# Counter offsets for the extra-window hand-offs and a peeled first trip in the node-update loops

A Trainium2 kernel in raw Bass, reviewed for correctness before it was run.

## The reference

~~~python
import numpy as np
import jax
import jax.numpy as jnp
def _softmax(x, axis=-1):
    return jax.nn.softmax(x, axis=axis)
def _gelu(x):
    return jax.nn.gelu(x, approximate=True)
def _silu(x):
    return jax.nn.silu(x)
def _sigmoid(x):
    return jax.nn.sigmoid(x)
def _layernorm(x, axis=-1, eps=1e-05):
    m = jnp.mean(x, axis=axis, keepdims=True)
    v = jnp.var(x, axis=axis, keepdims=True)
    return (x - m) / jnp.sqrt(v + eps)
def _scatter_add(tgt, idx, src, axis=0):
    return tgt.at[idx].add(src)
def _segment_sum(src, seg, n):
    return jax.ops.segment_sum(src, seg, n)
kernel_name = 'mk_gnn_resnorm_d1_gnn_r16_770e80'
def setup_inputs(seed: int=0):
    np.random.seed(seed)
    _w = jnp.asarray
    def _rec_inputs():
        import jax
        import jax.numpy as jnp
        _gk = jax.random.key(seed)
        x = 7.22e-05 + 1 * jax.random.normal(jax.random.fold_in(_gk, 1), (4096, 128), jnp.float32)
        _s = jax.random.randint(jax.random.fold_in(_gk, 2), (65536,), 0, 4096, jnp.int32)
        _d = jax.random.randint(jax.random.fold_in(_gk, 3), (65536,), 0, 4096, jnp.int32)
        _loop = jnp.arange(4096, dtype=jnp.int32)
        src = jnp.concatenate([_s, _d, _loop])
        dst = jnp.concatenate([_d, _s, _loop])
        _o = jnp.argsort(dst, stable=True)
        src = src[_o]
        dst = dst[_o]
        edge_attr_64 = -1.52775e-05 + 0.999936 * jax.random.normal(jax.random.fold_in(_gk, 11), (135168, 64), jnp.float32)
        return (x, src, dst, edge_attr_64)
    x, src, dst, edge_attr_64 = _rec_inputs()
    def _L0_gnn_setup():
        import jax, jax.numpy as jnp
        import numpy as np
        NUM_NODES = 128
        N = 4096
        E = 32768
        D = 128
        ED = 64
        H = 256
        M = 128
        U = 256
        def _mlp3(x, W1, b1, W2, b2, W3, b3):
            h = jax.nn.relu(x @ W1 + b1)
            h = jax.nn.relu(h @ W2 + b2)
            return h @ W3 + b3
        key = jax.random.key(seed)
        ks = jax.random.split(key, 16)
        s = 0.02
        inp = {'node_states': jax.random.normal(ks[0], (N, D), jnp.float32), 'edges': jax.random.normal(ks[1], (E, ED), jnp.float32), 'vertices': jax.random.randint(ks[2], (E, 2), 0, N, jnp.int32), 'mW1': jax.random.normal(ks[3], (2 * D + ED, H), jnp.float32) * s, 'mb1': jnp.zeros((H,), jnp.float32), 'mW2': jax.random.normal(ks[4], (H, H), jnp.float32) * s, 'mb2': jnp.zeros((H,), jnp.float32), 'mW3': jax.random.normal(ks[5], (H, M), jnp.float32) * s, 'mb3': jnp.zeros((M,), jnp.float32), 'uW1': jax.random.normal(ks[6], (D + M + D, U), jnp.float32) * s, 'ub1': jnp.zeros((U,), jnp.float32), 'uW2': jax.random.normal(ks[7], (U, U), jnp.float32) * s, 'ub2': jnp.zeros((U,), jnp.float32), 'uW3': jax.random.normal(ks[8], (U, D), jnp.float32) * s, 'ub3': jnp.zeros((D,), jnp.float32)}
        return inp
    _L0_gnn_all = _L0_gnn_setup()
    _L0_gnn_in = {k: v for k, v in _L0_gnn_all.items() if k in ('mW1', 'mb1', 'mW2', 'mb2', 'mW3', 'mb3', 'uW1', 'ub1', 'uW2', 'ub2', 'uW3', 'ub3')}
    del _L0_gnn_all
    return {'x': x, 'src': src, 'dst': dst, 'edge_attr_64': edge_attr_64, 'L0_gnn_mW1': _L0_gnn_in['mW1'], 'L0_gnn_mb1': _L0_gnn_in['mb1'], 'L0_gnn_mW2': _L0_gnn_in['mW2'], 'L0_gnn_mb2': _L0_gnn_in['mb2'], 'L0_gnn_mW3': _L0_gnn_in['mW3'], 'L0_gnn_mb3': _L0_gnn_in['mb3'], 'L0_gnn_uW1': _L0_gnn_in['uW1'], 'L0_gnn_ub1': _L0_gnn_in['ub1'], 'L0_gnn_uW2': _L0_gnn_in['uW2'], 'L0_gnn_ub2': _L0_gnn_in['ub2'], 'L0_gnn_uW3': _L0_gnn_in['uW3'], 'L0_gnn_ub3': _L0_gnn_in['ub3']}
def reference(x, src, dst, edge_attr_64, L0_gnn_mW1, L0_gnn_mb1, L0_gnn_mW2, L0_gnn_mb2, L0_gnn_mW3, L0_gnn_mb3, L0_gnn_uW1, L0_gnn_ub1, L0_gnn_uW2, L0_gnn_ub2, L0_gnn_uW3, L0_gnn_ub3):
    import jax
    import jax.numpy as jnp
    def _L0_gnn_ref(node_states, edges, vertices, mW1, mb1, mW2, mb2, mW3, mb3, uW1, ub1, uW2, ub2, uW3, ub3):
        import jax, jax.numpy as jnp
        import numpy as np
        NUM_NODES = 128
        N = 4096
        E = 32768
        D = 128
        ED = 64
        H = 256
        M = 128
        U = 256
        def _mlp3(x, W1, b1, W2, b2, W3, b3):
            h = jax.nn.relu(x @ W1 + b1)
            h = jax.nn.relu(h @ W2 + b2)
            return h @ W3 + b3
        nodes_i = node_states[vertices[:, 0]]
        nodes_j = node_states[vertices[:, 1]]
        messages = _mlp3(jnp.concatenate([nodes_i, nodes_j, edges], axis=1), mW1, mb1, mW2, mb2, mW3, mb3)
        summed = jax.ops.segment_sum(messages, vertices[:, 0], num_segments=N) + jax.ops.segment_sum(messages, vertices[:, 1], num_segments=N)
        paired = node_states.reshape(-1, 2, NUM_NODES, D)
        attention = jnp.concatenate([paired[:, 0] - paired[:, 1], paired[:, 1] - paired[:, 0]], axis=1).reshape(-1, D)
        upd_in = jnp.concatenate([node_states, summed, attention], axis=1)
        return _mlp3(upd_in, uW1, ub1, uW2, ub2, uW3, ub3)
    edge_index_t = jnp.stack([src, dst], axis=1)
    x = _layernorm(x + _L0_gnn_ref(x, edge_attr_64, edge_index_t, L0_gnn_mW1, L0_gnn_mb1, L0_gnn_mW2, L0_gnn_mb2, L0_gnn_mW3, L0_gnn_mb3, L0_gnn_uW1, L0_gnn_ub1, L0_gnn_uW2, L0_gnn_ub2, L0_gnn_uW3, L0_gnn_ub3), axis=-1)
    return x
_drawn_inputs = setup_inputs
def setup_inputs(seed=0):
    import zlib
    import numpy as np
    out = dict(_drawn_inputs(seed))
    spreads = {'L0_gnn_mb1': (0.0, 0.8),
     'L0_gnn_mb2': (0.0, 0.612),
     'L0_gnn_mb3': (0.0, 0.429),
     'L0_gnn_ub1': (0.0, 2.0),
     'L0_gnn_ub2': (0.0, 1.476),
     'L0_gnn_ub3': (0.0, 0.301)}
    factors = {'edge_attr_64': 8.0, 'L0_gnn_mW1': 8.0, 'L0_gnn_mW2': 5.611, 'L0_gnn_mW3': 2.772}
    for name, (base, spread) in spreads.items():
        noise = np.random.default_rng([zlib.crc32(name.encode()), seed]).standard_normal(out[name].shape)
        drawn = base * np.exp(spread * noise) if base else spread * noise
        out[name] = jnp.asarray(drawn.astype(out[name].dtype))
    for name, factor in factors.items():
        out[name] = (out[name] * factor).astype(out[name].dtype)
    return out
~~~

## The kernel before

This version passed the check below.

Parts that the change does not touch are left out, as marked.

~~~python
from contextlib import ExitStack
import concourse.bass as bass
from concourse import mybir
F32 = mybir.dt.float32
F32R = mybir.dt.float32r
I32 = mybir.dt.int32
I16 = mybir.dt.int16
U32 = mybir.dt.uint32
ALU = mybir.AluOpType
ACT = mybir.ActivationFunctionType
AX = mybir.AxisListType
P = 128
TILES = 4
CHUNK = TILES * P
EPS = 1e-5
def gnn_kernel(nc, x, src, dst, edge, mW1, mb1, mW2, mb2, mW3, mb3,
               uW1, ub1, uW2, ub2, uW3, ub3, out):
    N, D = x.shape
    E, ED = edge.shape
    H = mW2.shape[0]
    U = uW2.shape[0]
    NW = N // P
    NG = NW // TILES
    NQ = E // CHUNK
    NPAIR = E // (2 * P)
    NT = E // P
    R = max(r for r in range(2, P + 1, 2) if NPAIR % r == 0)
    G = NPAIR // R
    KH = H // P
    assert D == P and ED * 2 == P and H == 2 * P and U == 2 * P and NQ % 2 == 0 and NQ >= 6
    assert N % (2 * CHUNK) == 0
    p_table = nc.dram_tensor("p_table", (N, H), F32, kind="Internal").ap()
    rows16 = nc.dram_tensor("rows16", (2, E), I16, kind="Internal").ap()
    pair_stat = nc.dram_tensor("pair_stat", (2, NPAIR), F32, kind="Internal").ap()
    src_sum = [nc.dram_tensor(f"src_sum{t}", (N + P, D), F32, kind="Internal").ap() for t in range(TILES)]
    ctx = ExitStack()
    with ctx:
        def sb(name, shape, dt=F32):
            return ctx.enter_context(nc.sbuf_tensor(name, shape, dt))
        def sem(name):
            return ctx.enter_context(nc.semaphore(name))
# ... lines 42 to 73 left out
        def work(start, size, rows=P):
            assert start + size <= 15 * CHUNK
            return work_all[0:rows, start:start + size]
        h1 = work(0, 2 * CHUNK).rearrange("p (t f) -> p t f", t=TILES)
        h1T = work(2 * CHUNK, 2 * CHUNK).rearrange("p (k e) -> p k e", k=KH)
# ... lines 79 to 104 left out
        def bank(name):
            return ctx.enter_context(nc.psum_tensor(name, [P, CHUNK], F32))
# ... lines 107 to 166 left out
        xg_ready = sem("xg_ready")
        xg_used = sem("xg_used")
        xs_ready = sem("xs_ready")
        xs_summed = sem("xs_summed")
        xs_added = sem("xs_added")
        tabs_loaded = sem("tabs_loaded")
        x_group_ready = sem("x_group_ready")
        x_group_turned = sem("x_group_turned")
        update_xT_ready = sem("update_xT_ready")
        y_chain = sem("y_chain")
        u_chain = sem("u_chain")
        node_sum_ready = sem("node_sum_ready")
        node_sum_turned = sem("node_sum_turned")
        sumT_ready = sem("sumT_ready")
        att_ready = sem("att_ready")
        u1_pre = sem("u1_pre")
        u1_ready = sem("u1_ready")
        u2_pre = sem("u2_pre")
        u2_ready = sem("u2_ready")
        u3_pre = sem("u3_pre")
        var_ready = sem("var_ready")
        std_ready = sem("std_ready")
        y_ready = sem("y_ready")
        out_stored = sem("out_stored")
        tabs = p_rows.rearrange("p a t h -> p (a t h)").rearrange("p (k w f) -> p k w f", k=TILES, f=D)
        sum_01, sum_23 = msg, hot_dst_x
# ... lines 193 to 201 left out
        rstd = hot_dst[:, 0, 3, 0:TILES]
        NWEIGHT = 15
        x_v = x.rearrange("(w p) f -> p w f", p=P)
        e_v = edge.rearrange("(pr p s) f -> p pr s f", p=P, s=2)
        out_v = out.rearrange("(w p) f -> p w f", p=P)
        p_v = p_table.rearrange("(w p) f -> p w f", p=P)
        tab_v = [t[0:N, :].rearrange("(w p) f -> p w f", p=P) for t in src_sum]
        def rows_view(h, which):
            return rows[:, h, which, :].rearrange("p (pr j s) -> p pr s j", pr=2, s=2)
        def by_pair(tile):
            return tile.rearrange("p (pr s) j -> p pr s j", s=2)
        def tile_cols(table, q):
            cols = table[:, bass.ds(q * TILES, TILES)].rearrange("p (pr s) -> p pr s", s=2)
            return cols.unsqueeze(3).to_broadcast([P, 2, 2, P])
        def window(eng, q):
            return eng.value_load(meta[0:1, bass.ds(q, 1), 0:1].rearrange("a b c -> a (b c)"), min_val=0, max_val=NW - 1)
        def visits(eng, q):
            lo, hi = (eng.value_load(meta[0:1, bass.ds(q, 1), i:i + 1].rearrange("a b c -> a (b c)"),
                                     min_val=0, max_val=NQ * NW) for i in (1, 2))
            return lo, hi
        def extra_window(eng, w, k, lo):
            return nc.s_assert_within(eng.snap(w + 1 + k - lo), 0, NW - 1)
        block = ctx.enter_context(nc.Block())
        @block.sync
        def _(sp):
            sp.dma_start(idx_i[:, 0:G * 256].rearrange("r (g j) -> r g j", g=G),
                         src.rearrange("(g r j) -> r g j", r=R, j=256)).then_inc(idx_loaded, 16)
            sp.dma_start(idx_i[:, G * 256:].rearrange("r (g j) -> r g j", g=G),
                         dst.rearrange("(g r j) -> r g j", r=R, j=256)).then_inc(idx_loaded, 16)
# ... lines 231 to 262 left out
            def load_chunk(q, h, first):
                if not first:
                    sp.wait_ge(e_split_done, q - 1)
                sp.dma_start(e_raw[:, h, :, :].rearrange("p (pr s) f -> p pr (s f)", s=2),
                             e_v[:, bass.ds(q * 2, 2)].rearrange("p pr s f -> p pr (s f)")).then_inc(e_loaded[h], 16)
                if not first:
                    sp.wait_ge(hot_ready, q - 1)
                sp.dma_start(rows[:, h, :, :],
                             rows16[:, bass.ds(q * CHUNK, CHUNK)].unsqueeze(0).to_broadcast([P, 2, CHUNK])
                             ).then_inc(rows_loaded[h], 16)
            for h in range(2):
                load_chunk(h, h, True)
            with sp.Fori(0, NG // 2) as i:
                for h in range(2):
                    sp.wait_ge(pq_read, TILES * (2 * i + h + 1))
                    sp.dma_start(p_v[:, bass.ds((2 * i + h) * TILES, TILES), :], p_rows[:, h, :, :]).then_inc(p_stored[h], 16)
            with sp.Fori(1, NQ // 2) as b:
                for h in range(2):
                    load_chunk(2 * b + h, h, False)
# ... lines 282 to 287 left out
            def store_out(g):
                sp.wait_ge(y_ready, g + 1)
                sp.dma_start(out_v[:, bass.ds(g * TILES, TILES), :], y_norm).then_inc(out_stored, 16)
            load_tabs(0)
            with sp.Fori(0, NG - 1) as g:
                sp.wait_ge(node_sum_ready, g + 1)
                load_tabs(g + 1)
                store_out(g)
            store_out(NG - 1)
            sp.wait_ge(out_stored, 16 * NG)
        @block.gpsimd
        def _(pool):
# ... lines 300 to 306 left out
            def gather(q, h, first):
                if not first:
                    pool.wait_ge(h1_ready, 2 * q - 2)
                pool.wait_ge(gather_idx_ready, q + 1)
                pool.sem_inc(gather_turn, 1)
                for t in range(TILES):
                    pool.indirect_dma_start(
                        p_rows[:, h, t, :], None, p_table,
                        bass.IndirectOffsetOnAxis(ap=gather_idx[:, h, t:t + 1], axis=0)).then_inc(gathered[h], 16)
            def scatter(q, h):
# ... lines 317 to 319 left out
                pool.wait_ge(msg_sum_ready, q + 1)
                pool.sem_inc(scatter_turn, 1)
                for t in range(TILES):
                    pool.indirect_dma_start(
                        src_sum[t], bass.IndirectOffsetOnAxis(ap=scatter_idx[:, h, t:t + 1], axis=0),
                        msg_sum[:, h, t, :], None, compute_op=ALU.add).then_inc(scattered[t], 16)
            for h in range(2):
                pool.wait_ge(p_stored[h], 8 * NG)
            pool.wait_ge(tables_zeroed, 32 * TILES)
            gather(0, 0, True)
            gather(1, 1, True)
            gather(2, 0, False)
            gather(3, 1, False)
            scatter(0, 0)
            with pool.Fori(1, NQ // 2 - 1) as b:
                gather(2 * b + 2, 0, False)
                scatter(2 * b - 1, 1)
                gather(2 * b + 3, 1, False)
                scatter(2 * b, 0)
            scatter(NQ - 3, 1)
            scatter(NQ - 2, 0)
            scatter(NQ - 1, 1)
        @block.tensor
        def _(pe):
            pe.wait_ge(idx_cast, 1)
            pe.wait_ge(masks, 1)
            banks = [ps_m, ps_s]
            n = 0
            for a in range(2):
                for g in range(G):
                    for s in range(2):
                        if n >= 2:
                            pe.wait_ge(idxT_ready, n - 1)
                        by_tile = idx_f[:, a, g * 256:(g + 1) * 256].rearrange("r (j s) -> r s j", s=2)
                        pe.transpose(banks[n % 2][:, 0:R], by_tile[:, s, :], ident[0:R, 0:R]).then_inc(idx_turned, 1)
                        n += 1
            pe.wait_ge(x_loaded, 16)
            pe.wait_ge(weights_loaded, 16 * NWEIGHT)
            def turn_x(g):
# ... lines 359 to 363 left out
            turn_x(0)
            for g in range(NG):
                if g + 1 < NG:
                    turn_x(g + 1)
                pe.wait_ge(xT_ready, g + 1)
# ... lines 369 to 378 left out
            def turn_edges(q, first=False):
                pe.wait_ge(e_split_done, q + 1)
                if not first:
                    pe.wait_ge(eT_ready, q)
                for t in range(TILES):
                    last = pe.transpose(ps_e[:, t * P:(t + 1) * P], e_split[:, t, :], ident[:, :])
                last.then_inc(e_turned, 1)
            def layer1(q, first=False):
                w = window(pe, q)
                lo, hi = visits(pe, q)
                pe.wait_ge(eT_ready, q + 1)
                if not first:
                    pe.wait_ge(h1T_ready, 2 * q)
                for t in range(TILES):
                    at = ps_h1[t // 2][:, (t % 2) * H:(t % 2 + 1) * H]
                    for n, w1 in enumerate((w1c_hi, w1c_lo)):
                        pe.matmul(at, eT[:, t * P:(t + 1) * P], w1[:, :], start=(t % 2 == 0 and n == 0), stop=False,
                                  skip_group_check=True)
                pe.wait_ge(hot_gather_ready, q + 1)
# ... lines 398 to 403 left out
                last.then_inc(h1_pre, 1)
                with pe.If(lo < hi):
                    with pe.Fori(lo, hi) as k:
                        wx = extra_window(pe, w, k, lo)
                        pe.wait_ge(xg_ready, k + 1)
                        for t in range(TILES):
                            at = ps_h1[t // 2][:, (t % 2) * H:(t % 2 + 1) * H]
                            for table in (q_hi, q_lo):
                                last = pe.matmul(at, hot_gather_x[:, t, :],
                                                 table[:, bass.ds(wx, 1), :].rearrange("p a f -> p (a f)"),
                                                 start=False, stop=True, skip_group_check=True)
                        last.then_inc(xg_used, 1)
            def turn_h1(q):
                pe.wait_ge(h1_ready, 2 * q + 1)
# ... lines 418 to 426 left out
            def sum_messages(q, h, first):
                pe.wait_ge(msg_ready, q + 1)
                pe.wait_ge(hot_ready, q + 1)
                if not first:
                    pe.wait_ge(msg_sum_ready, q)
                for t in range(TILES):
                    last = pe.matmul(ps_s[:, t * D:(t + 1) * D], same_src[:, h, t, :], msg[:, t, :],
                                     start=True, stop=True)
                last.then_inc(src_summed, 1)
                if not first:
                    pe.wait_ge(acc_added, q)
                for t in range(TILES):
                    last = pe.matmul(ps_o[:, 0:D], hot_dst[:, h, t, :], msg[:, t, :],
                                     start=(t == 0), stop=(t == TILES - 1))
                last.then_inc(dst_summed, 1)
                lo, hi = visits(pe, q)
                with pe.If(lo < hi):
                    with pe.Fori(lo, hi) as k:
                        pe.wait_ge(xs_ready, k + 1)
                        pe.wait_ge(xs_added, k)
                        for t in range(TILES):
                            last = pe.matmul(ps_o[:, 2 * D:3 * D], hot_dst_x[:, t, :], msg[:, t, :],
                                             start=(t == 0), stop=(t == TILES - 1))
                        last.then_inc(xs_summed, 1)
            def layer2(q, first=False):
                for m in range(KH):
                    pe.wait_ge(h1T_ready, 2 * q + KH)
                    if not first:
                        pe.wait_ge(h2T_ready, 2 * q - 1 + m)
                    for k in range(KH):
                        last = pe.matmul(ps_h2[m][:, :], w2[:, k, m * P:(m + 1) * P], h1T[:, k, :],
                                         start=(k == 0), stop=(k == KH - 1))
                    last.then_inc(h2_pre, 1)
            def layer3(q, first=False):
                pe.wait_ge(h2T_ready, 2 * q + 2)
                if not first:
                    pe.wait_ge(msg_ready, q)
                for t in range(TILES):
                    for k in range(KH):
                        last = pe.matmul(ps_m[:, t * D:(t + 1) * D], h2T[:, k, t * P:(t + 1) * P], w3[:, k, :],
                                         start=(k == 0), stop=(k == KH - 1))
                last.then_inc(m_pre, 1)
            def step(q, h, last=False):
                turn_h1(q)
                if not last:
                    turn_edges(q + 1)
                if not (isinstance(q, int) and q == 0):
                    sum_messages(q - 1, 1 - h, isinstance(q, int) and q == 1)
                layer2(q, isinstance(q, int) and q == 0)
                if not last:
                    layer1(q + 1)
                layer3(q, isinstance(q, int) and q == 0)
            turn_edges(0, True)
            layer1(0, True)
            step(0, 0)
            step(1, 1)
            with pe.Fori(1, NQ // 2 - 1) as b:
                step(2 * b, 0)
                step(2 * b + 1, 1)
            step(NQ - 2, 0)
            step(NQ - 1, 1, last=True)
            sum_messages(NQ - 1, 1, False)
            pe.wait_ge(h1T_ready, 2 * NQ)
            pe.wait_ge(msg_sum_ready, NQ)
            pe.wait_ge(msg_ready, NQ)
            pe.wait_ge(acc_added, NQ)
            def update(g):
                pe.wait_ge(x_group_ready, g + 1)
                pe.wait_ge(update_xT_ready, g)
                for k in range(TILES):
                    last = pe.transpose(ps_e[:, k * P:(k + 1) * P], x_group[:, k, :], ident[:, :])
                last.then_inc(x_group_turned, 1)
                pe.wait_ge(node_sum_ready, g + 1)
                pe.wait_ge(sumT_ready, g)
                for k in range(TILES):
                    last = pe.transpose(ps_s[:, k * P:(k + 1) * P], node_sum[:, k, :], ident[:, :])
                last.then_inc(node_sum_turned, 1)
                pe.wait_ge(sumT_ready, g + 1)
                pe.wait_ge(att_ready, g + 1)
                pe.wait_ge(u1_ready, 2 * g)
                for m in range(2):
                    for k, part in enumerate((xT[:, 0, :], sumT, attT)):
                        last = pe.matmul(ps_h1[m][:, :], uw1[:, k, m * P:(m + 1) * P], part, start=(k == 0), stop=(k == 2))
                    last.then_inc(u1_pre, 1)
                pe.wait_ge(u1_ready, 2 * g + 2)
                pe.wait_ge(u2_ready, 2 * g)
                for m in range(2):
                    for k in range(2):
                        last = pe.matmul(ps_h2[m][:, :], uw2[:, k, m * P:(m + 1) * P], u1T[:, k, :], start=(k == 0), stop=(k == 1))
                    last.then_inc(u2_pre, 1)
                pe.wait_ge(u2_ready, 2 * g + 2)
                pe.wait_ge(y_ready, g)
                for t in range(TILES):
                    for k in range(2):
                        last = pe.matmul(ps_m[:, t * D:(t + 1) * D], u2T[:, k, t * P:(t + 1) * P], uw3[:, k, :],
                                         start=(k == 0), stop=(k == 1))
                last.then_inc(u3_pre, 1)
            with pe.Fori(0, NG) as g:
                update(g)
        @block.scalar
        def _(act):
            act.wait_ge(weights_loaded, 16 * NWEIGHT)
            act.activation(w1c_hi[:, :], w1c[:, :], ACT.Copy).then_inc(w1c_hi_done, 1)
            for g in range(NG):
                act.wait_ge(x_turned, g + 1)
                if g >= 2:
                    act.wait_ge(pq_done, TILES * (g - 1))
                act.activation(xT[:, g % 2, :], ps_h1[g % 2][:, :], ACT.Copy).then_inc(xT_ready, 1)
                for k in range(TILES):
                    w = g * TILES + k
                    act.wait_ge(pq_done, w + 1)
                    act.activation(q_hi[:, w, :], ps_h2[w % 2][:, H:2 * H], ACT.Copy).then_inc(q_hi_done, 1)
            def copy_eT(q, first=False):
                act.wait_ge(e_turned, q + 1)
                if not first:
                    act.wait_ge(h1_pre, q)
                act.activation(eT[:, :], ps_e[:, :], ACT.Copy).then_inc(eT_ready, 1)
            def relu_h1(q, first=False):
                for k in range(KH):
                    act.wait_ge(h1_turned, 2 * q + k + 1)
                    if not first and k == 0:
                        act.wait_ge(h2_pre, 2 * q)
                    act.activation(h1T[:, k, :], ps_h1[k][:, :], ACT.Relu).then_inc(h1T_ready, 1)
            def relu_h2(q, first=False):
                for m in range(KH):
                    act.wait_ge(h2_pre, 2 * q + m + 1)
                    if not first and m == 0:
                        act.wait_ge(m_pre, q)
                    act.activation(h2T[:, m, :], ps_h2[m][:, :], ACT.Relu, bias=b2_col[:, m:m + 1]).then_inc(h2T_ready, 1)
            def copy_msg_sum(q, h, first=False):
                act.wait_ge(src_summed, q + 1)
                if not first:
                    act.wait_ge(scatter_turn, q)
                act.activation(msg_sum[:, h, :, :], ps_s[:, :].rearrange("p (t f) -> p t f", t=TILES),
                               ACT.Copy).then_inc(msg_sum_ready, 1)
            def step(q, h, b, last=False):
                zero = isinstance(q, int) and q == 0
                relu_h1(q, zero)
                if not last:
                    copy_eT(q + 1)
                if not zero:
                    copy_msg_sum(q - 1, 1 - h, isinstance(q, int) and q <= 2)
                if not (last or (isinstance(q, int) and q >= NQ - 2)):
                    split_edges(q + 2, h, b + 1)
                relu_h2(q, zero)
            def split_edges(q, h, b):
                act.wait_ge(e_loaded[h], 16 * b + 16)
                if not (isinstance(q, int) and q == 0):
                    act.wait_ge(e_turned, q)
                act.activation(e_split[:, :, 0:ED].bitcast(F32R), e_raw[:, h, :, :], ACT.Copy).then_inc(e_hi_done, 1)
            act.wait_ge(q_lo_done, NW)
            split_edges(0, 0, 0)
            copy_eT(0, True)
            split_edges(1, 1, 0)
            step(0, 0, 0)
            step(1, 1, 0)
            with act.Fori(1, NQ // 2 - 1) as b:
                step(2 * b, 0, b)
                step(2 * b + 1, 1, b)
            step(NQ - 2, 0, NQ // 2 - 1)
            step(NQ - 1, 1, NQ // 2 - 1, last=True)
            copy_msg_sum(NQ - 1, 1)
            for t in range(TILES):
                act.wait_ge(scattered[t], 16 * NQ)
            def update(g):
                act.wait_ge(x_group_turned, g)
                act.activation(x_group, x_sb[:, bass.ds(g * TILES, TILES), :], ACT.Copy).then_inc(x_group_ready, 1)
                act.wait_ge(x_group_turned, g + 1)
                act.wait_ge(u1_pre, 2 * g)
                act.wait_ge(att_ready, g)
                act.activation(xT[:, 0, :], ps_e[:, :], ACT.Copy).then_inc(update_xT_ready, 1)
                act.wait_ge(node_sum_turned, g + 1)
                act.activation(sumT, ps_s[:, :], ACT.Copy).then_inc(sumT_ready, 1)
                for m in range(2):
                    act.wait_ge(u1_pre, 2 * g + m + 1)
                    act.wait_ge(u2_pre, 2 * g)
                    act.activation(u1T[:, m, :], ps_h1[m][:, :], ACT.Relu, bias=ub1_col[:, m:m + 1]).then_inc(u1_ready, 1)
                for m in range(2):
                    act.wait_ge(u2_pre, 2 * g + m + 1)
                    act.wait_ge(u3_pre, g)
                    act.activation(u2T[:, m, :], ps_h2[m][:, :], ACT.Relu, bias=ub2_col[:, m:m + 1]).then_inc(u2_ready, 1)
                act.wait_ge(var_ready, g + 1)
                act.activation(std, mean_var[:, :, 1], ACT.Sqrt).then_inc(std_ready, 1)
            with act.Fori(0, NG) as g:
                update(g)
        @block.vector
        def _(dve):
            chained = [0]
            def chain(ins):
                chained[0] += 1
                ins.then_inc(dve_chain, 1)
                dve.wait_ge(dve_chain, chained[0])
            dve.wait_ge(idx_loaded, 32)
            dve.tensor_copy(idx_f, idx_i.rearrange("r (a j) -> r a j", a=2)).then_inc(idx_cast, 1)
            dve.tensor_copy(idx_s, idx_i.rearrange("r (a j) -> r a j", a=2)).then_inc(idx_cast, 1)
            dve.wait_ge(idx_cast, 2)
            by_pair_dst = idx_f[:, 1, :].rearrange("r (g j) -> r g j", g=G)
            dve.tensor_reduce(pair_mm[:, 0, :], by_pair_dst, AX.X, ALU.min).then_inc(idx_cast, 1)
            dve.tensor_reduce(pair_mm[:, 1, :], by_pair_dst, AX.X, ALU.max).then_inc(idx_cast, 1)
            dve.wait_ge(consts, 3)
            dve.tensor_scalar(ident[:, :], node_row[:, 0:P], win_col[:, 0:1], None, ALU.is_equal).then_inc(masks, 1)
            dve.tensor_scalar(before[:, :], node_row[:, 0:P], win_col[:, 0:1], None, ALU.is_lt).then_inc(masks, 1)
            dve.wait_ge(weights_loaded, 16 * NWEIGHT)
            dve.wait_ge(w1c_hi_done, 1)
            dve.tensor_tensor(w1c_lo[:, :], w1c[:, :], w1c_hi[:, :], ALU.subtract).then_inc(w1c_ready, 1)
            n = 0
            for a, table in enumerate((srcT, dstT)):
# ... lines 634 to 658 left out
            for w in range(NW):
                g, k = w // TILES, w % TILES
                dve.wait_ge(q_hi_done, w + 1)
                if g >= 2 and k == 0:
                    dve.wait_ge(p_stored[g % 2], 16 * (g // 2))
                dve.tensor_tensor(p_rows[:, g % 2, k, :], ps_h2[w % 2][:, 0:H], b1_all[:, :], ALU.add).then_inc(pq_read, 1)
                dve.tensor_tensor(q_lo[:, w, :], ps_h2[w % 2][:, H:2 * H], q_hi[:, w, :], ALU.subtract).then_inc(q_lo_done, 1)
            def pick_gather_idx(q, h, b):
                if b is not None:
                    dve.wait_ge(gathered[h], 16 * TILES * b)
                dve.tensor_copy(gather_idx[:, h, :], srcT[:, bass.ds(q * TILES, TILES)]).then_inc(gather_idx_ready, 1)
# ... lines 670 to 672 left out
                                  ALU.subtract).then_inc(e_split_done, 1)
            def make_hot_gather(q, h, b, first=False):
                w = window(dve, q)
                dve.wait_ge(rows_loaded[h], 16 * b + 16)
                if not first:
                    dve.wait_ge(h1_pre, q)
                dve.tensor_scalar(by_pair(hot_gather[:, :, :]), rows_view(h, 1), win_col[:, bass.ds(w, 1)], None,
                                  ALU.is_equal).then_inc(hot_gather_ready, 1)
            def extra_hot_gather(q, h):
                w = window(dve, q)
                lo, hi = visits(dve, q)
                with dve.If(lo < hi):
                    with dve.Fori(lo, hi) as k:
                        wx = extra_window(dve, w, k, lo)
                        dve.wait_ge(xg_used, k)
                        dve.tensor_scalar(by_pair(hot_gather_x[:, :, :]), rows_view(h, 1), win_col[:, bass.ds(wx, 1)],
                                          None, ALU.is_equal).then_inc(xg_ready, 1)
                dve.wait_ge(xg_used, hi)
            def hot_rows(tile, q, w):
                nodes = node_row[:, bass.ds(w * P, P)]
                return dve.tensor_tensor(by_pair(tile), nodes.unsqueeze(1).unsqueeze(1).to_broadcast([P, 2, 2, P]),
                                         tile_cols(dstT, q), ALU.is_equal)
            def make_hot(q, h, first=False):
                w = window(dve, q)
                if not first:
                    dve.wait_ge(counted, q)
                    dve.wait_ge(dst_summed, q - 1)
                    dve.wait_ge(scatter_turn, q)
                dve.tensor_tensor(by_pair(same_src[:, h]), rows_view(h, 0), tile_cols(srcT, q), ALU.is_equal
                                  ).then_inc(same_ready, 1)
                for t in range(TILES):
                    view = rows[:, h, 0, :].rearrange("p (pr j s) -> p pr s j", pr=2, s=2)[:, t // 2, t % 2, :]
                    last = dve.scalar_tensor_tensor(scratch[:, t, :], view, srcT[:, bass.ds(q * TILES + t, 1)], before[:, :],
                                                    ALU.is_equal, ALU.mult, accum_out=earlier[:, t:t + 1])
                last.then_inc(counted, 1)
                hot_rows(hot_dst[:, h], q, w).then_inc(hot_ready, 1)
                dve.wait_ge(counted, q + 1)
                dve.scalar_tensor_tensor(to_spare[:, :], earlier[:, :], 0.0, spareT[:, bass.ds(q * TILES, TILES)],
                                         ALU.is_gt, ALU.mult).then_inc(spare_found, 1)
                dve.wait_ge(spare_found, q + 1)
                dve.tensor_tensor(scatter_idx[:, h, :], to_spare[:, :], srcT[:, bass.ds(q * TILES, TILES)],
                                  ALU.add).then_inc(scatter_idx_ready, 1)
            def add_to_acc(q):
                w = window(dve, q)
                lo, hi = visits(dve, q)
                if not (isinstance(q, int) and q == 0):
                    dve.wait_ge(acc_added, q)
                    dve.wait_ge(xs_added, lo)
                dve.wait_ge(dst_summed, q + 1)
                row = acc[:, bass.ds(w, 1), :].rearrange("p a f -> p (a f)")
                dve.tensor_tensor(row, row, ps_o[:, 0:D], ALU.add).then_inc(acc_added, 1)
                with dve.If(lo < hi):
                    with dve.Fori(lo, hi) as k:
                        wx = extra_window(dve, w, k, lo)
                        dve.wait_ge(xs_summed, k)
                        hot_rows(hot_dst_x, q, wx).then_inc(xs_ready, 1)
                        dve.wait_ge(acc_added, q + 1)
                        dve.wait_ge(xs_added, k)
                        dve.wait_ge(xs_summed, k + 1)
                        rowx = acc[:, bass.ds(wx, 1), :].rearrange("p a f -> p (a f)")
                        dve.tensor_tensor(rowx, rowx, ps_o[:, 2 * D:3 * D], ALU.add).then_inc(xs_added, 1)
            def add_h1(q, h, b, first=False):
                extra_hot_gather(q, h)
                dve.wait_ge(h1_pre, q + 1)
                dve.wait_ge(gathered[h], 16 * TILES * (b + 1))
                if not first:
                    dve.wait_ge(h1_turned, 2 * q)
                for j in range(2):
                    dve.tensor_tensor(h1[:, 2 * j:2 * j + 2, :], ps_h1[j][:, :].rearrange("p (t f) -> p t f", t=2),
                                      p_rows[:, h, 2 * j:2 * j + 2, :], ALU.add).then_inc(h1_ready, 1)
            def add_b3(q, first=False):
                dve.wait_ge(m_pre, q + 1)
                if not first:
                    dve.wait_ge(dst_summed, q)
                dve.tensor_tensor(msg, ps_m[:, :].rearrange("p (t f) -> p t f", t=TILES),
                                  b3_all[:, :].unsqueeze(1).to_broadcast([P, TILES, D]), ALU.add).then_inc(msg_ready, 1)
            def step(q, h, b, tail=0):
                zero = isinstance(q, int) and q == 0
                nb = b + 1 if h else b
                if tail < 1:
                    pick_gather_idx(q + 2, h, b + 1)
                if tail < 2:
                    make_hot_gather(q + 1, 1 - h, nb)
                make_hot(q, h, isinstance(q, int) and q < 2)
                if tail < 1:
                    low_edges(q + 2, h)
                if not zero:
                    add_to_acc(q - 1)
                if tail < 2:
# ... lines 762 to 765 left out
            for h in range(2):
                dve.wait_ge(p_stored[h], 8 * NG)
            pick_gather_idx(0, 0, None)
            pick_gather_idx(1, 1, None)
            make_hot_gather(0, 0, 0, True)
            low_edges(0, 0)
            low_edges(1, 1)
            add_h1(0, 0, 0, True)
            step(0, 0, 0)
            step(1, 1, 0)
            with dve.Fori(1, NQ // 2 - 1) as b:
                step(2 * b, 0, b)
                step(2 * b + 1, 1, b)
            step(NQ - 2, 0, NQ // 2 - 1, tail=1)
            step(NQ - 1, 1, NQ // 2 - 1, tail=2)
            add_to_acc(NQ - 1)
            def sum_nodes(g):
                dve.wait_ge(tabs_loaded, 16 * TILES * (g + 1))
                dve.wait_ge(node_sum_turned, g)
                dve.tensor_tensor(sum_01, tabs[:, 0], tabs[:, 1], ALU.add).then_inc(u_chain, 1)
                dve.tensor_tensor(sum_23, tabs[:, 2], tabs[:, 3], ALU.add).then_inc(u_chain, 1)
                dve.wait_ge(u_chain, 4 * g + 2)
                dve.tensor_tensor(sum_01, sum_01, sum_23, ALU.add).then_inc(u_chain, 1)
                dve.wait_ge(u_chain, 4 * g + 3)
                dve.tensor_tensor(node_sum, sum_01, acc[:, bass.ds(g * TILES, TILES), :], ALU.add).then_inc(node_sum_ready, 1)
                dve.wait_ge(node_sum_ready, g + 1)
                dve.sem_inc(u_chain, 1)
            def attention(g):
                dve.wait_ge(update_xT_ready, g + 1)
                dve.wait_ge(u1_pre, 2 * g)
                xw = xT[:, 0, :].rearrange("p (i s n) -> p i s n", s=2, n=P)
                aw = attT.rearrange("p (i s n) -> p i s n", s=2, n=P)
                dve.tensor_tensor(aw[:, :, 0, :], xw[:, :, 0, :], xw[:, :, 1, :], ALU.subtract)
                dve.tensor_tensor(aw[:, :, 1, :], xw[:, :, 1, :], xw[:, :, 0, :], ALU.subtract).then_inc(att_ready, 1)
            def normalize(g):
                dve.wait_ge(u3_pre, g + 1)
                dve.tensor_tensor(y, ps_m[:, :].rearrange("p (t f) -> p t f", t=TILES),
                                  x_sb[:, bass.ds(g * TILES, TILES), :], ALU.add).then_inc(y_chain, 1)
                dve.wait_ge(y_chain, 5 * g + 1)
                dve.tensor_tensor(y, y, ub3_all[:, :].unsqueeze(1).to_broadcast([P, TILES, D]), ALU.add).then_inc(y_chain, 1)
                dve.wait_ge(y_chain, 5 * g + 2)
                for t in range(TILES):
                    last = dve.bn_stats(y_stats[:, t, :], y[:, t, :])
                last.then_inc(y_chain, 1)
                dve.wait_ge(y_chain, 5 * g + 3)
                dve.sem_inc(aggregate_turn, 1)
                for t in range(TILES):
                    last = dve.bn_aggr(mean_var[:, t, :], y_stats[:, t, :])
                last.then_inc(y_chain, 1)
                dve.wait_ge(y_chain, 5 * g + 4)
                dve.tensor_scalar(mean_var[:, :, 1], mean_var[:, :, 1], EPS, None, ALU.add).then_inc(var_ready, 1)
                dve.wait_ge(std_ready, g + 1)
                dve.reciprocal(rstd, std).then_inc(y_chain, 1)
                dve.wait_ge(y_chain, 5 * g + 5)
                dve.wait_ge(out_stored, 16 * g)
                for t in range(TILES):
                    last = dve.tensor_scalar(y_norm[:, t, :], y[:, t, :], mean_var[:, t, 0:1], rstd[:, t:t + 1],
                                             ALU.subtract, ALU.mult)
                last.then_inc(y_ready, 1)
            dve.wait_ge(msg_sum_ready, NQ)
            for t in range(TILES):
                dve.wait_ge(scattered[t], 16 * NQ)
            sum_nodes(0)
            with dve.Fori(0, NG - 1) as g:
                attention(g)
                sum_nodes(g + 1)
                normalize(g)
            attention(NG - 1)
            normalize(NG - 1)
_INS = ['x', 'src', 'dst', 'edge_attr_64', 'L0_gnn_mW1', 'L0_gnn_mb1', 'L0_gnn_mW2', 'L0_gnn_mb2', 'L0_gnn_mW3',
        'L0_gnn_mb3', 'L0_gnn_uW1', 'L0_gnn_ub1', 'L0_gnn_uW2', 'L0_gnn_ub2', 'L0_gnn_uW3', 'L0_gnn_ub3']
def kernel(**inputs):
    import numpy as _np
    import concourse.bacc as _bacc
    from concourse import mybir as _mybir
    from concourse.bass_utils import run_bass_kernel_spmd as _run
    nc = _bacc.Bacc("TRN2", target_bir_lowering=False, num_devices=1)
    arrays, args = {}, []
    for name in _INS:
        a = _np.ascontiguousarray(inputs[name])
        arrays[f"in_{name}_dram"] = a
        args.append(nc.dram_tensor(f"in_{name}_dram", a.shape, _mybir.dt.from_np(a.dtype), kind="ExternalInput").ap())
    shape = tuple(inputs['x'].shape)
    args.append(nc.dram_tensor("out_0_dram", shape, _mybir.dt.float32, kind="ExternalOutput").ap())
    gnn_kernel(nc, *args)
    r = _run(nc, [arrays], core_ids=[0])
    return r.results[0]["out_0_dram"]
~~~

## The change

The kernel uses rolling semaphore counters whose first wait in many places asks for zero and so orders nothing. The change removes such waits. The three counters of the data-dependent extra-window path, `xg_used`, `xs_summed` and `xs_added`, each get one initial credit from the engine that owns them, and every wait on them rises by one. In the node-update phase the first group is peeled off on the tensor, scalar and vector engines, and a helper `later(n)` leaves out the waits that concern a previous group.

~~~diff
--- before.py
+++ after.py
@@ -212,8 +212,10 @@
             return tile.rearrange("p (pr s) j -> p pr s j", s=2)
         def tile_cols(table, q):
             cols = table[:, bass.ds(q * TILES, TILES)].rearrange("p (pr s) -> p pr s", s=2)
             return cols.unsqueeze(3).to_broadcast([P, 2, 2, P])
+        def later(n):
+            return not (isinstance(n, int) and n == 0)
         def window(eng, q):
             return eng.value_load(meta[0:1, bass.ds(q, 1), 0:1].rearrange("a b c -> a (b c)"), min_val=0, max_val=NW - 1)
         def visits(eng, q):
             lo, hi = (eng.value_load(meta[0:1, bass.ds(q, 1), i:i + 1].rearrange("a b c -> a (b c)"),
@@ -340,8 +342,10 @@
             scatter(NQ - 2, 0)
             scatter(NQ - 1, 1)
         @block.tensor
         def _(pe):
+            pe.sem_inc(xg_used, 1)
+            pe.sem_inc(xs_summed, 1)
             pe.wait_ge(idx_cast, 1)
             pe.wait_ge(masks, 1)
             banks = [ps_m, ps_s]
             n = 0
@@ -442,9 +446,9 @@
                 lo, hi = visits(pe, q)
                 with pe.If(lo < hi):
                     with pe.Fori(lo, hi) as k:
                         pe.wait_ge(xs_ready, k + 1)
-                        pe.wait_ge(xs_added, k)
+                        pe.wait_ge(xs_added, k + 1)
                         for t in range(TILES):
                             last = pe.matmul(ps_o[:, 2 * D:3 * D], hot_dst_x[:, t, :], msg[:, t, :],
                                              start=(t == 0), stop=(t == TILES - 1))
                         last.then_inc(xs_summed, 1)
@@ -469,9 +473,9 @@
             def step(q, h, last=False):
                 turn_h1(q)
                 if not last:
                     turn_edges(q + 1)
-                if not (isinstance(q, int) and q == 0):
+                if later(q):
                     sum_messages(q - 1, 1 - h, isinstance(q, int) and q == 1)
                 layer2(q, isinstance(q, int) and q == 0)
                 if not last:
                     layer1(q + 1)
@@ -491,38 +495,44 @@
             pe.wait_ge(msg_ready, NQ)
             pe.wait_ge(acc_added, NQ)
             def update(g):
                 pe.wait_ge(x_group_ready, g + 1)
-                pe.wait_ge(update_xT_ready, g)
+                if later(g):
+                    pe.wait_ge(update_xT_ready, g)
                 for k in range(TILES):
                     last = pe.transpose(ps_e[:, k * P:(k + 1) * P], x_group[:, k, :], ident[:, :])
                 last.then_inc(x_group_turned, 1)
                 pe.wait_ge(node_sum_ready, g + 1)
-                pe.wait_ge(sumT_ready, g)
+                if later(g):
+                    pe.wait_ge(sumT_ready, g)
                 for k in range(TILES):
                     last = pe.transpose(ps_s[:, k * P:(k + 1) * P], node_sum[:, k, :], ident[:, :])
                 last.then_inc(node_sum_turned, 1)
                 pe.wait_ge(sumT_ready, g + 1)
                 pe.wait_ge(att_ready, g + 1)
-                pe.wait_ge(u1_ready, 2 * g)
+                if later(g):
+                    pe.wait_ge(u1_ready, 2 * g)
                 for m in range(2):
                     for k, part in enumerate((xT[:, 0, :], sumT, attT)):
                         last = pe.matmul(ps_h1[m][:, :], uw1[:, k, m * P:(m + 1) * P], part, start=(k == 0), stop=(k == 2))
                     last.then_inc(u1_pre, 1)
                 pe.wait_ge(u1_ready, 2 * g + 2)
-                pe.wait_ge(u2_ready, 2 * g)
+                if later(g):
+                    pe.wait_ge(u2_ready, 2 * g)
                 for m in range(2):
                     for k in range(2):
                         last = pe.matmul(ps_h2[m][:, :], uw2[:, k, m * P:(m + 1) * P], u1T[:, k, :], start=(k == 0), stop=(k == 1))
                     last.then_inc(u2_pre, 1)
                 pe.wait_ge(u2_ready, 2 * g + 2)
-                pe.wait_ge(y_ready, g)
+                if later(g):
+                    pe.wait_ge(y_ready, g)
                 for t in range(TILES):
                     for k in range(2):
                         last = pe.matmul(ps_m[:, t * D:(t + 1) * D], u2T[:, k, t * P:(t + 1) * P], uw3[:, k, :],
                                          start=(k == 0), stop=(k == 1))
                 last.then_inc(u3_pre, 1)
-            with pe.Fori(0, NG) as g:
+            update(0)
+            with pe.Fori(1, NG) as g:
                 update(g)
         @block.scalar
         def _(act):
             act.wait_ge(weights_loaded, 16 * NWEIGHT)
@@ -570,9 +580,9 @@
                     split_edges(q + 2, h, b + 1)
                 relu_h2(q, zero)
             def split_edges(q, h, b):
                 act.wait_ge(e_loaded[h], 16 * b + 16)
-                if not (isinstance(q, int) and q == 0):
+                if later(q):
                     act.wait_ge(e_turned, q)
                 act.activation(e_split[:, :, 0:ED].bitcast(F32R), e_raw[:, h, :, :], ACT.Copy).then_inc(e_hi_done, 1)
             act.wait_ge(q_lo_done, NW)
             split_edges(0, 0, 0)
@@ -588,35 +598,41 @@
             copy_msg_sum(NQ - 1, 1)
             for t in range(TILES):
                 act.wait_ge(scattered[t], 16 * NQ)
             def update(g):
-                act.wait_ge(x_group_turned, g)
+                if later(g):
+                    act.wait_ge(x_group_turned, g)
                 act.activation(x_group, x_sb[:, bass.ds(g * TILES, TILES), :], ACT.Copy).then_inc(x_group_ready, 1)
                 act.wait_ge(x_group_turned, g + 1)
-                act.wait_ge(u1_pre, 2 * g)
-                act.wait_ge(att_ready, g)
+                if later(g):
+                    act.wait_ge(u1_pre, 2 * g)
+                    act.wait_ge(att_ready, g)
                 act.activation(xT[:, 0, :], ps_e[:, :], ACT.Copy).then_inc(update_xT_ready, 1)
                 act.wait_ge(node_sum_turned, g + 1)
                 act.activation(sumT, ps_s[:, :], ACT.Copy).then_inc(sumT_ready, 1)
                 for m in range(2):
                     act.wait_ge(u1_pre, 2 * g + m + 1)
-                    act.wait_ge(u2_pre, 2 * g)
+                    if later(g):
+                        act.wait_ge(u2_pre, 2 * g)
                     act.activation(u1T[:, m, :], ps_h1[m][:, :], ACT.Relu, bias=ub1_col[:, m:m + 1]).then_inc(u1_ready, 1)
                 for m in range(2):
                     act.wait_ge(u2_pre, 2 * g + m + 1)
-                    act.wait_ge(u3_pre, g)
+                    if later(g):
+                        act.wait_ge(u3_pre, g)
                     act.activation(u2T[:, m, :], ps_h2[m][:, :], ACT.Relu, bias=ub2_col[:, m:m + 1]).then_inc(u2_ready, 1)
                 act.wait_ge(var_ready, g + 1)
                 act.activation(std, mean_var[:, :, 1], ACT.Sqrt).then_inc(std_ready, 1)
-            with act.Fori(0, NG) as g:
+            update(0)
+            with act.Fori(1, NG) as g:
                 update(g)
         @block.vector
         def _(dve):
             chained = [0]
             def chain(ins):
                 chained[0] += 1
                 ins.then_inc(dve_chain, 1)
                 dve.wait_ge(dve_chain, chained[0])
+            dve.sem_inc(xs_added, 1)
             dve.wait_ge(idx_loaded, 32)
             dve.tensor_copy(idx_f, idx_i.rearrange("r (a j) -> r a j", a=2)).then_inc(idx_cast, 1)
             dve.tensor_copy(idx_s, idx_i.rearrange("r (a j) -> r a j", a=2)).then_inc(idx_cast, 1)
             dve.wait_ge(idx_cast, 2)
@@ -683,12 +699,12 @@
                 lo, hi = visits(dve, q)
                 with dve.If(lo < hi):
                     with dve.Fori(lo, hi) as k:
                         wx = extra_window(dve, w, k, lo)
-                        dve.wait_ge(xg_used, k)
+                        dve.wait_ge(xg_used, k + 1)
                         dve.tensor_scalar(by_pair(hot_gather_x[:, :, :]), rows_view(h, 1), win_col[:, bass.ds(wx, 1)],
                                           None, ALU.is_equal).then_inc(xg_ready, 1)
-                dve.wait_ge(xg_used, hi)
+                dve.wait_ge(xg_used, hi + 1)
             def hot_rows(tile, q, w):
                 nodes = node_row[:, bass.ds(w * P, P)]
                 return dve.tensor_tensor(by_pair(tile), nodes.unsqueeze(1).unsqueeze(1).to_broadcast([P, 2, 2, P]),
                                          tile_cols(dstT, q), ALU.is_equal)
@@ -714,22 +730,22 @@
                                   ALU.add).then_inc(scatter_idx_ready, 1)
             def add_to_acc(q):
                 w = window(dve, q)
                 lo, hi = visits(dve, q)
-                if not (isinstance(q, int) and q == 0):
+                if later(q):
                     dve.wait_ge(acc_added, q)
-                    dve.wait_ge(xs_added, lo)
+                    dve.wait_ge(xs_added, lo + 1)
                 dve.wait_ge(dst_summed, q + 1)
                 row = acc[:, bass.ds(w, 1), :].rearrange("p a f -> p (a f)")
                 dve.tensor_tensor(row, row, ps_o[:, 0:D], ALU.add).then_inc(acc_added, 1)
                 with dve.If(lo < hi):
                     with dve.Fori(lo, hi) as k:
                         wx = extra_window(dve, w, k, lo)
-                        dve.wait_ge(xs_summed, k)
+                        dve.wait_ge(xs_summed, k + 1)
                         hot_rows(hot_dst_x, q, wx).then_inc(xs_ready, 1)
                         dve.wait_ge(acc_added, q + 1)
-                        dve.wait_ge(xs_added, k)
-                        dve.wait_ge(xs_summed, k + 1)
+                        dve.wait_ge(xs_added, k + 1)
+                        dve.wait_ge(xs_summed, k + 2)
                         rowx = acc[:, bass.ds(wx, 1), :].rearrange("p a f -> p (a f)")
                         dve.tensor_tensor(rowx, rowx, ps_o[:, 2 * D:3 * D], ALU.add).then_inc(xs_added, 1)
             def add_h1(q, h, b, first=False):
                 extra_hot_gather(q, h)
@@ -780,9 +796,10 @@
             step(NQ - 1, 1, NQ // 2 - 1, tail=2)
             add_to_acc(NQ - 1)
             def sum_nodes(g):
                 dve.wait_ge(tabs_loaded, 16 * TILES * (g + 1))
-                dve.wait_ge(node_sum_turned, g)
+                if later(g):
+                    dve.wait_ge(node_sum_turned, g)
                 dve.tensor_tensor(sum_01, tabs[:, 0], tabs[:, 1], ALU.add).then_inc(u_chain, 1)
                 dve.tensor_tensor(sum_23, tabs[:, 2], tabs[:, 3], ALU.add).then_inc(u_chain, 1)
                 dve.wait_ge(u_chain, 4 * g + 2)
                 dve.tensor_tensor(sum_01, sum_01, sum_23, ALU.add).then_inc(u_chain, 1)
@@ -791,9 +808,10 @@
                 dve.wait_ge(node_sum_ready, g + 1)
                 dve.sem_inc(u_chain, 1)
             def attention(g):
                 dve.wait_ge(update_xT_ready, g + 1)
-                dve.wait_ge(u1_pre, 2 * g)
+                if later(g):
+                    dve.wait_ge(u1_pre, 2 * g)
                 xw = xT[:, 0, :].rearrange("p (i s n) -> p i s n", s=2, n=P)
                 aw = attT.rearrange("p (i s n) -> p i s n", s=2, n=P)
                 dve.tensor_tensor(aw[:, :, 0, :], xw[:, :, 0, :], xw[:, :, 1, :], ALU.subtract)
                 dve.tensor_tensor(aw[:, :, 1, :], xw[:, :, 1, :], xw[:, :, 0, :], ALU.subtract).then_inc(att_ready, 1)
@@ -816,21 +834,25 @@
                 dve.tensor_scalar(mean_var[:, :, 1], mean_var[:, :, 1], EPS, None, ALU.add).then_inc(var_ready, 1)
                 dve.wait_ge(std_ready, g + 1)
                 dve.reciprocal(rstd, std).then_inc(y_chain, 1)
                 dve.wait_ge(y_chain, 5 * g + 5)
-                dve.wait_ge(out_stored, 16 * g)
+                if later(g):
+                    dve.wait_ge(out_stored, 16 * g)
                 for t in range(TILES):
                     last = dve.tensor_scalar(y_norm[:, t, :], y[:, t, :], mean_var[:, t, 0:1], rstd[:, t:t + 1],
                                              ALU.subtract, ALU.mult)
                 last.then_inc(y_ready, 1)
             dve.wait_ge(msg_sum_ready, NQ)
             for t in range(TILES):
                 dve.wait_ge(scattered[t], 16 * NQ)
-            sum_nodes(0)
-            with dve.Fori(0, NG - 1) as g:
+            def step_update(g):
                 attention(g)
                 sum_nodes(g + 1)
                 normalize(g)
+            sum_nodes(0)
+            step_update(0)
+            with dve.Fori(1, NG - 1) as g:
+                step_update(g)
             attention(NG - 1)
             normalize(NG - 1)
 _INS = ['x', 'src', 'dst', 'edge_attr_64', 'L0_gnn_mW1', 'L0_gnn_mb1', 'L0_gnn_mW2', 'L0_gnn_mb2', 'L0_gnn_mW3',
         'L0_gnn_mb3', 'L0_gnn_uW1', 'L0_gnn_ub1', 'L0_gnn_uW2', 'L0_gnn_ub2', 'L0_gnn_uW3', 'L0_gnn_ub3']
~~~

## The check

The check is the build for the chip, then a run in the instruction-level simulator with its race detector on. The run must end, and the outputs must be finite and agree with the reference within bounds. The ways it can end:

A. it passes
B. a data race: two accesses to the same memory (SBUF, PSUM or DRAM) that nothing orders, a PSUM bank conflict among them
C. a semaphore race: a wait that different increments can meet, or an increment or clear that is not ordered with a wait and can change what the wait sees
D. deadlock or hang: instructions wait on each other for ever, whether the build finds the cycle, the simulator stops, or the run times out
E. NaN or inf turns up in an output or on the way
F. wrong values: finite, but they differ from the reference by more than the check allows
G. a read of memory that was never written or still holds another tile's data, or an access out of bounds
H. the build refuses the kernel: no space, an operand or instruction that the hardware rules do not allow, or a check of the builder such as low-precision accumulation
I. the chip stops the program with an error

## The review, before the run

**Extra-window counters (highest risk).** A missed offset here would give an early read or a hang.

- `xg_used`: the tensor engine gives one credit with `pe.sem_inc(xg_used, 1)`, then one per extra visit with `last.then_inc(xg_used, 1)`. Before visit k the value is 1 + k. The vector engine waits `xg_used, k + 1` before it rewrites `hot_gather_x`, so k matmul groups have finished reading. The closing wait `hi + 1` means all hi visits are done. With no extra visits in chunk 0, hi = 0 and the credit alone meets the wait.
- `xs_summed`: one credit from the tensor engine, then one per visit. `k + 1` before `hot_rows(hot_dst_x, ...)` means visits 0..k-1 are done. `k + 2` before reading `ps_o[:, 2 * D:3 * D]` means visit k is done. If this wait had stayed at k + 1, PSUM would be read early; it was raised.
- `xs_added`: one credit from `dve.sem_inc(xs_added, 1)`, then one per add. The tensor engine's `k + 1` before it overwrites the `ps_o` columns means k adds are done. In `add_to_acc`, `lo + 1` means all visits of earlier chunks are done, and the inner `k + 1` guards the `rowx` read-modify-write.
- `xg_ready` and `xs_ready` got no credit, and their waits stay at `k + 1`. This is consistent.

**Deadlock on the first visit.** At k = 0 the vector engine waits for `xg_used` ≥ 1 and `xs_summed` ≥ 1. Both credits are the first instructions of the tensor stream, before any wait there. The tensor engine's `xs_added` ≥ 1 is met by the first vector instruction. No cycle arises.

**Semaphore race.** Each of the three semaphores is still raised by one engine only. The credit precedes every other increment in that engine's program order. The first matmul increment of `xg_used` also needs `xg_ready`, which needs the wait that the credit meets. So value 1 can come only from the credit, and the same holds for the other two. The passing version already mixes both kinds of increment on `u_chain`: `dve.sem_inc(u_chain, 1)` followed by `then_inc(u_chain, 1)` in the next trip. An increment at the start of a stream is not new either, since SP's first DMAs raise `idx_loaded`.

**Peeled loops.** N = 4096 gives NW = 32 and NG = 8.

- Tensor and scalar run group 0, then 1..7, which is 8 updates each.
- Vector runs `sum_nodes(0)`, `step_update(0)`, trips 1..6, then `attention(7)` and `normalize(7)`. That is 8 of each, in the old order.
- `sum_nodes(1)` from the peeled step has `later(1)` true, so `node_sum_turned` ≥ 1 is kept.
- A loop variable is not an int, so `later(g)` is true on every looped trip.
- Each wait dropped at g = 0 asked for 0: g, 2 * g or 16 * g. None held anything back.

**Reuse at group 0.** Real waits still protect the PSUM banks: `eT_ready` NQ in the last `layer1` for `ps_e`, `msg_sum_ready` NQ for `ps_s`, `h1T_ready` 2 * NQ for `ps_h1`, `h2T_ready` in the last `layer3` for `ps_h2`, and `msg_ready` NQ for `ps_m`. `sum_23` aliases `hot_dst_x`; the final `xs_summed, k + 2` shows that its last matmul read is over. `y_norm` has no earlier store at g = 0.

**Build.** `bass.ds(0, TILES)` with a Python int was already used by `sum_nodes(0)`. Sums of registers and constants such as `k + 1` were already wait values. `hi + 1`, `lo + 1` and `k + 2` add a few short-lived registers. Copy and Relu are filler functions in every activation table set, so the peeled Sqrt does not disturb the next trip.

**Numerics.** No arithmetic, shape or address changes.

**Least trusted place.** The `xs_summed` / `xs_added` exchange deserves the least trust, along with any wait on these counters in lines not shown. The visible users all agree, and the omitted ranges look to belong to other hand-offs.

Chances: A 0.90, B 0.02, C 0.03, D 0.02, E 0.003, F 0.007, G 0.005, H 0.01, I 0.005.

Forecast: A.

## The result

The version passed the check.

## Which parts matter

Each of these was run through the same check:

- the change without its part at lines 495 to 512 (from `pe.wait_ge(update_xT_ready, g)`) of the kernel before: passed the check
- the change without its part at lines 518 to 596 (from `pe.wait_ge(y_ready, g)`) of the kernel before: passed the check
- the change without its part at lines 687 to 784 (from `dve.wait_ge(xg_used, k)`) of the kernel before: failed with a data race ("PsumBankConflict: PSUM bank conflict (core 0): PE WRITE(ps_h1a) and the earlier DVE READ(ps_h1a) both use PSUM bank 1, partitions 0-31, and nothing orders them: the earlier instruction is DVE instruction #247 and engine PE is only synchronized with DVE instructions through #246. Two engines may not access one 2048-byte PSUM bank within the same 32-partition quadrant at the same time, reads included and whether or not their bytes overlap (here partitions 0-127 on DVE and 0-127 on PE): the bank is one single-ported RAM per partition and the hardware does n")

## Why

**Credit and waits move together.** `pe.sem_inc(xg_used, 1)`, `pe.sem_inc(xs_summed, 1)` and `dve.sem_inc(xs_added, 1)` lift each counter by one for the whole kernel. Every wait shown on those counters rises by one too, so each wait still asks for the same number of finished visits.

**`xg_used`, the place a run decides.** The tensor engine raises `h1_pre` before it enters `with pe.If(lo < hi):`. So `dve.wait_ge(h1_pre, q + 1)` in `add_h1` does not cover the extra matmuls into `ps_h1`. The inner waits `dve.wait_ge(xg_used, k + 1)` cover the earlier visits; among the waits shown, only the closing wait `dve.wait_ge(xg_used, hi + 1)` covers the last one.

Take lo = 0 and hi = 2. The counter is 1 from the credit, 2 after visit 0 and 3 after visit 1. The wait for 3 is met only when both visits have written `ps_h1`. The old wait for `hi`, with the credit in place, would be met at 2. The read in `add_h1` could then meet visit 1's matmul on the same bank. With hi = 1 the credit alone would meet it.

The run without the part at lines 687 to 784 left the vector engine's waits low while the credits stayed. It failed with "PE WRITE(ps_h1a) and the earlier DVE READ(ps_h1a) both use PSUM bank 1, partitions 0-31, and nothing orders them". That matches the pair which the closing wait separates. The message also says "engine PE is only synchronized with DVE instructions through #246", with the read at #247. That fits a visit's matmul ordered by `xg_ready` after the mask was built but not after the later read. The message does not name the matmul, so this link is a reading of the code.

**`xs_summed` and `xs_added`.** On visit k the vector engine builds `hot_dst_x` after `xs_summed` ≥ k + 1, meaning k earlier visits are done. The tensor engine overwrites `ps_o[:, 2 * D:3 * D]` after `xs_added` ≥ k + 1, meaning k adds are done. The vector engine reads those columns after `xs_summed` ≥ k + 2, meaning visit k is done. A last wait left at k + 1 would be met on visit 0 by the credit, before the matmul. That slip alone was not run. It was in the failed run too, but the report shown concerned `ps_h1a`.

**No hang on visit 0.** The vector engine waits for 1 on `xg_used` and on `xs_summed`, and the credits for both stand first in the tensor stream. Without them, the vector engine would wait for a count that the tensor engine raises only after `xg_ready` or `xs_ready`, which the vector engine gives later. That is a deadlock by the code; not run.

**The peel changes no order.** `later(0)` drops only waits whose target at group 0 was zero. NG is 32 / 4 = 8. Tensor and scalar run group 0 and then 1 to 7. The vector engine runs `step_update` for 0 and then 1 to 6, then the tail for 7. The runs without the parts at lines 495 to 512 and 518 to 596 both passed, so keeping those zero waits, or the tensor engine's single loop from 0, makes no difference to this check.

**Not settled.** The failed run dropped several edits at once, so it does not isolate the closing wait from the others. The raised tensor wait on `xs_added`, the three credits, the scalar engine's edits after line 596 and the edits after line 784 were not run alone.

## On a chip

The simulator's race detector stands in for real overlap; on the chip, accesses of two engines that meet on one PSUM bank and quadrant are not arbitrated: the run completes with an error status and colliding reads mostly get wrong data, as the Trainium skill's PSUM page states. An unordered pair may also happen not to overlap, or give wrong data near the edge of the overlap without the error. No chip run is shown, so that real timing agrees rests on the semaphore order read from the code.

## The review in hindsight

The forecast was right. The deciding step was counting each counter as credit plus visits, above all "The closing wait `hi + 1` means all hi visits are done." The failed run supports that line: with the vector waits left low, the report was a `ps_h1a` conflict between the tensor and vector engines.

One gap is on the `xg_used` side. The review named "The `xs_summed` / `xs_added` exchange" as least trusted and spelled out the slip of a single wait only there. The failure shown came on `ps_h1a`, which the `xg_used` hand-off guards; since that run lowered the vector waits of both hand-offs, it does not show the other exchange to be safer. The review did not say that `h1_pre` is raised before the extra visits, so that, among the waits shown, the closing wait alone keeps `add_h1` off the bank during the last visit. The order of `last.then_inc(h1_pre, 1)` and `with pe.If(lo < hi):` shows it.

## What to carry to other kernels

When a counter gets an initial credit that is not meant to loosen any wait, list every wait on it on every engine and check that each rises by the same amount; a wait left behind by a credit of one is met one event early. Give special care to the closing wait after a data-dependent loop, since a semaphore raised before that loop says nothing about the loop's own PSUM writes. Waits that ask for zero order nothing, and here two runs that kept some of them passed alike.
